# A change to a kernel

A Trainium2 kernel in Tile. Each change is traced through the code before it is run; then its result is given, and at the end why.

## The inputs

The reference program's inputs, by name, type and shape:

~~~text
x: float32 [4, 512, 512]
ctx_1024: float32 [4, 512, 256]
L0_xattn_Wq: float32 [128, 256]
L0_xattn_bq: float32 [128]
L0_xattn_Wk: float32 [128, 256]
L0_xattn_bk: float32 [128]
L0_ffn_ln1_w: float32 [512]
L0_ffn_ln2_w: float32 [512]
L0_ffn_wq: float32 [512, 2048]
L0_ffn_wk: float32 [512, 2048]
L0_ffn_wv: float32 [512, 2048]
L0_ffn_wo: float32 [2048, 512]
L0_ffn_gate_w: float32 [16, 512]
L0_ffn_eg_w: float32 [16, 352, 512]
L0_ffn_eu_w: float32 [16, 352, 512]
L0_ffn_ed_w: float32 [16, 512, 352]
L0_ffn_sg_w: float32 [704, 512]
L0_ffn_su_w: float32 [704, 512]
L0_ffn_sd_w: float32 [512, 704]
~~~

## The kernel

This version passes the check below. Parts that the changes do not touch are left out, as marked.

~~~python
import math
from contextlib import ExitStack
import concourse.bass as bass
import concourse.tile as tile
from concourse import mybir
from concourse.masks import make_identity
from concourse._compat import with_exitstack
F16 = mybir.dt.float16
F32 = mybir.dt.float32
I32 = mybir.dt.int32
U32 = mybir.dt.uint32
AF = mybir.ActivationFunctionType
ALU = mybir.AluOpType
AX = mybir.AxisListType
P = 128
B, S, D = 4, 512, 512
T = B * S
C = D // P
NT = S // P
CC = 256 // P
H, HD = 16, 128
G = 8
HG = H // G
GW = HG * HD
E, K, I = 16, 6, 352
SI = 704
G2 = 2 * I
IP = 3 * P
SR = SI - 5 * P
LB = T // P
CAP = 832
STEPS, DC = (3, 10), 32
CAPS = [CAP - DC * sum(r >= s for s in STEPS) for r in range(E)]
OFFS = [1 + sum(CAPS[:r]) for r in range(E + 1)]
FB = min(CAPS) // P
CUT = FB // 2 * P
CW = CAP - CUT
HB = 64
ON = 60
ROWS = E * T + 1
WS = 256.0
HS = 16.0
VS = 64.0
PS = 4096.0
GS = 8.0
LAG = 1
MLAG = 2
PSC = 1.0 / (HS * WS)
@with_exitstack
def xattn_moe_block_kernel(ctx: ExitStack, tc: tile.TileContext, x, xT, ctxT, wqkx, bqk, ln1, ln2,
                           wqk, wv, wo, gate, ew0, ew1, ed, sgu, sd, out, stop=None):
    nc = tc.nc
    const = ctx.enter_context(tc.tile_pool(name="const", bufs=1))
    hpool = ctx.enter_context(tc.tile_pool(name="hpool", bufs=4))
    dram = ctx.enter_context(tc.tile_pool(name="dram", bufs=1, space=bass.MemoryType.DRAM))
    psum = ctx.enter_context(tc.tile_pool(name="psum", bufs=1, space=bass.MemoryType.PSUM))
    NB = dict(a=3, s=3, w=2)
    def bank(tag, name):
        return psum.tile([P, 512], F32, tag=tag, name=name, bufs=NB[tag])
    pin = tc.keep_in_program_order
    def split(hi, lo, src, scale):
        return (nc.scalar.activation(hi, src, AF.Copy, scale=scale),
                nc.vector.scalar_tensor_tensor(lo, src, scale, hi, ALU.mult, ALU.subtract))
    def split1(hi, lo, src, eng=nc.vector):
        return (nc.scalar.activation(hi, src, AF.Copy),
                eng.tensor_tensor(lo, src, hi, ALU.subtract))
    def mm3(o, terms, start=True, stop=True, hold=None):
        n = len(terms)
        for j, (lh, ll, rh, rl) in enumerate(terms):
            ins = nc.tensor.matmul(o, lh, rh, start=start and j == 0, stop=False)
            if hold and j == 0:
                after(ins, hold)
            nc.tensor.matmul(o, lh, rl, start=False, stop=False)
            ins = nc.tensor.matmul(o, ll, rh, start=False, stop=stop and j == n - 1)
        return ins
    def flip(o, i):
        return nc.sync.dma_start_transpose(out=o, in_=i)
    def after(ins, first):
        tc.add_manual_dep(ins.ins, first.ins.name,
                          mybir.DependencyInfo(mybir.DependencyClass.NoSync, mybir.DependencyReason.DATA),
                          reason="order on the queue")
    mhalf = const.tile([P, NT], F32, name="mhalf")
    nc.vector.memset(mhalf, -0.5)
    def rsqrt(o, v, eps):
        n = o.shape[1]
        nc.vector.tensor_scalar(o, v, eps, None, ALU.add)
        return nc.gpsimd.tensor_tensor(o, o, mhalf[:, :n], ALU.pow)
    ident = const.tile([P, P], F32, name="ident")
    make_identity(nc, ident)
    tri = const.tile([P, P], F32, name="tri")
# ... lines 91 to 93 left out
    causal = const.tile([P, S], F32, name="causal")
    nc.vector.memset(causal, 0.0)
    nc.vector.tensor_scalar(causal[:, S - P:], tri, -1e9, None, ALU.mult)
    su = const.tile([P, P], F16, name="su")
    nc.vector.tensor_copy(su, tri)
    onesm = const.tile([P, P], F16, name="onesm")
    nc.vector.memset(onesm, 1.0)
    ioi = const.tile([P, E], I32, name="ioi")
    nc.gpsimd.iota(ioi, pattern=[[1, E]], base=0, channel_multiplier=0)
    ioe = const.tile([P, E], F32, name="ioe")
    nc.vector.tensor_copy(ioe, ioi)
    kp1 = const.tile([P, K], F32, name="kp1")
    nc.vector.tensor_scalar(kp1, ioe[:, :K], 1.0, None, ALU.add)
    ebase = const.tile([P, E], F32, name="ebase")
    nc.vector.tensor_scalar(ebase, ioe, float(T), 1.0, ALU.mult, ALU.add)
    iopi = const.tile([P, 1], I32, name="iopi")
    nc.gpsimd.iota(iopi, pattern=[[0, 1]], base=0, channel_multiplier=1)
    iop = const.tile([P, 1], F32, name="iop")
    nc.vector.tensor_copy(iop, iopi)
    hid_d = [dram.tile([P, NT, D], F32, name=f"hid_d{b}") for b in range(B)]
    x1_d = [dram.tile([P, NT, D], F32, name=f"x1_d{b}") for b in range(B)]
    wqk_d = [dram.tile([P, 2048], F16, name=f"wqk_d{h}") for h in range(H)]
    wv_d = [dram.tile([P, 8 * GW], F16, name=f"wv_d{g}") for g in range(G)]
    wo_d = [dram.tile([P, 2 * HG * D], F16, name=f"wo_d{g}") for g in range(G)]
    xs_d = dram.tile([ROWS, 2 * D], F16, name="xs_d")
    r_d = [dram.tile([P, NT, D], F32, name=f"r_d{b}") for b in range(B)]
    y_d = dram.tile([OFFS[E], D], F32, name="y_d")
    yo_d = dram.tile([ROWS, D], F32, name="yo_d")
    cw = const.tile([P, B * NT, K], F32, name="cw")
    tid = const.tile([P, B * NT, K], F32, name="tid")
    slot = const.tile([P, B * NT, K], F32, name="slot")
    slotu = const.tile([P, B * NT, K], U32, name="slotu")
    macc = const.tile([P, E], F16, tag="macc", name="macc0", bufs=3)
    nc.vector.memset(macc, 0.0)
    scat = []
    zz = {}
# ... lines 130 to 132 left out
    rp = rctx.enter_context(tc.tile_pool(name="rp", bufs=1, reuse_waits="tile"))
    h2ps = {}
    bctx = ctx.enter_context(ExitStack())
    def bpool(name, bufs=2, stack=None):
        return (stack or bctx).enter_context(tc.tile_pool(name=name, bufs=bufs, reuse_waits="tile"))
    actx = ctx.enter_context(ExitStack())
    ap_ = actx.enter_context(tc.tile_pool(name="ap", bufs=1, side="right", reuse_waits="tile"))
    at_ = actx.enter_context(tc.tile_pool(name="at", bufs=2, side="right", reuse_waits="tile"))
    asm = actx.enter_context(tc.tile_pool(name="asm", bufs=4, side="right", reuse_waits="tile"))
# ... lines 142 to 149 left out
    def feed(b):
        return nc.gpsimd if b > 1 else nc.sync
    def ctx_load(b):
        t = stg.tile([P, 1024], F32, tag="st", name="ct32").rearrange("p (c s) -> p c s", c=CC)
        feed(b).dma_start(t, ctxT[b])
        return t
    zero = causal[:, :S // 2].bitcast(F16)
    def warm(n, first=None):
        ps = bank("w", "warm")
        for _ in range(n):
            ins = nc.tensor.matmul(ps, onesm, zero, start=True, stop=True)
            if first:
                after(ins, first)
    warm(10)
    ct0 = ctx_load(0)
    wx32 = at_.tile([P, 2 * CC * P], F32, tag="f", name="wx32")
    nc.sync.dma_start(wx32, wqkx.rearrange("p a c d -> p (a c d)"))
    wxp = ap_.tile([P, 2, 2 * CC * P], F16, name="wxp")
    split(wxp[:, 0], wxp[:, 1], wx32, WS)
    bx = ap_.tile([P, 2], F32, name="bx")
    nc.sync.dma_start(bx, bqk)
    ln1b = ap_.tile([P, D], F32, name="ln1b")
    early_st, x2s = {}, {}
    def xattn(b):
        ct32 = ctx_load(b) if b else ct0
        def turned(j):
            t = (stg if b else wg).tile([P, 1024], F32, tag="st" if b else "wo", name="xT32")
            feed(b).dma_start(t, xT[b, j])
            return t
        if b == 0:
            xT32 = [turned(j) for j in range(2)]
        xt = (ap_ if b else x2p).tile([P, NT, D], F32, tag="xt" if b else "x2", name=f"xt{b}")
        feed(b).dma_start(xt, x[b].rearrange("(t p) d -> p t d", p=P))
        if b == 0:
            nc.sync.dma_start(ln1b, ln1.partition_broadcast(P))
            for nm, src in (("wqk0", wqk[0]), ("wv0", wv[0])):
                t = vp.tile([P, NT, 2, GW], F16, tag="vt", name=f"{nm}_st")
                early_st[nm] = t.rearrange("p t a d -> p (t a d)").bitcast(F32)
                nc.sync.dma_start(early_st[nm], src)
        ctp = ap_.tile([P, 2, CC, S], F16, tag="lnp", name="ctp")
        for j, ins in enumerate(split(ctp[:, 0], ctp[:, 1], ct32, HS)):
            if b == 1:
                after(ins, zz["calm"][j])
        spare = dict(pm=[(he, "pe3"), (xp, "h2"), (he, "pe3"), (xp, "x1t")],
                     pn=[(hq, "qk0"), (hq, "qk1"), (he, "pn3"), (rp, "h2p")], hh=[(he, "pn3"), (rp, "h2p")])
        spare.update(hu=spare["pm"], qf=spare["pm"])
        used = {}
        def tmp(nm, dt):
            n = 1024 if dt is F16 else S
            if b:
                return at_.tile([P, n], dt, tag="h" if dt is F16 else "f", name=nm)
            i = used[nm] = used.get(nm, -1) + 1
            pool, tag = spare[nm][i % len(spare[nm])]
            return pool.tile([P, n], dt, tag=tag, name=nm, bufs={"h2": 1, "x1t": 1, "h2p": 4}.get(tag))
        def pair(t):
            return t, t[:, :S], t[:, S:]
        def wide(nm):
            return (ap_ if b else ht).tile([P, 2 * C, S], F16, tag=nm if b else "pt", name=f"{nm}{b}")
        lnp = None if b else wide("lnp")
        ptp = wide("ptp")
        rs = asm.tile([P, NT], F32, name="rs4", bufs=2)
        nb = asm.tile([P, NT], F32, name="nb4", bufs=2)
        def stats():
            mv = asm.tile([P, NT, 2], F32, name="mvs", bufs=2)
            for m in range(NT):
                st = asm.tile([P, 6], F32, name="st")
                ins = nc.vector.bn_stats(st, xt[:, m, :])
                if b < 2:
                    after(ins, zz["hh", 0] if b else zz["sm", 0][1])
                nc.vector.bn_aggr(mv[:, m, :], st)
            ins = nc.vector.tensor_scalar(rs, mv[:, :, 1], 1e-5, PS * PS, ALU.add, ALU.mult)
# ... lines 221 to 226 left out
        def center(t):
            nc.gpsimd.tensor_scalar(xt[:, t, :], xt[:, t, :], nb[:, t:t + 1], None, ALU.add)
        def turn(j, t):
            hi, lo = (lnp[:, o + 2 * j:o + 2 * j + 2, :].rearrange("p c s -> p (c s)") for o in (0, C))
            ins = nc.scalar.activation(hi, t, AF.Copy)
            if b == 0:
                after(ins, zz["qf"])
            nc.gpsimd.tensor_tensor(lo, t, hi, ALU.subtract)
        qk = []
        for a in range(2):
            ps = bank("a", f"xq{b}_{a}")
            w0 = [a * CC * P + c * P for c in range(CC)]
            zz["xq"] = mm3(ps, [(wxp[:, 0, w0[c]:w0[c] + P], wxp[:, 1, w0[c]:w0[c] + P],
                      ctp[:, 0, c, :], ctp[:, 1, c, :]) for c in range(CC)],
                hold=zz["xm", 0, 3] if b == 1 and a >= 1 else None)
            t = ap_.tile([P, 2, S], F16, name=f"xqk{a}")
            qf = tmp("qf", F32)
            nc.scalar.activation(t[:, 0], ps, AF.Identity, bias=bx[:, a:a + 1], scale=PSC)
            zz["qf"] = nc.scalar.activation(qf, ps, AF.Identity, bias=bx[:, a:a + 1], scale=PSC)
            nc.vector.tensor_tensor(t[:, 1], qf, t[:, 0], ALU.subtract)
            qk.append(t)
        if b == 0:
            warm(8, zz["xq"])
# ... lines 250 to 254 left out
        for m in range(NT):
# ... lines 256 to 265 left out
            ps = bank("s", f"en{b}_{m}")
            last = mm3(ps, [(qk[0][:, 0, ml], qk[0][:, 1, ml], qk[1][:, 0], qk[1][:, 1])])
            nm = asm.tile([P, 1], F32, name="nm")
            ins = nc.vector.tensor_reduce(nm, ps, AX.X, ALU.max, negate=True)
            if b == 1:
                after(ins, zz["hh", 0])
            pm = tmp("pm", F32)
            sm = asm.tile([P, 1], F32, name="sm")
            nc.scalar.activation(pm, ps, AF.Exp, bias=nm, accum_out=sm)
            rc = asm.tile([P, 1], F32, name="rc")
            nc.vector.reciprocal(rc, sm)
            nc.vector.tensor_scalar(rc, rc, PS, None, ALU.mult)
            pn, hi, lo = pair(tmp("pn", F16))
            zz["sm", b] = split(hi, lo, pm, rc)
            zz["ptp", b] = flip(ptp[:, :, ml], pn)
            yield
        if b == 0:
            stats()
            after(nc.vector.tensor_scalar(ln1b, ln1b, HS, None, ALU.mult), zz["calm"][1])
            for t in range(NT):
                center(t)
            warm(22, last)
        if b < 2:
            x2s[b] = x2p.tile([P, NT, D], F32, tag="x2", name="x2")
        hT[b] = hpool.tile([P, 2 * C, S], F16, tag="hT", name=f"hT{b}")
        for t in range(NT):
            ps = bank("w", f"xm{b}_{t}")
            tl = slice(t * P, (t + 1) * P)
            xv = xt[:, t, :]
            zz["xm", b, t] = mm3(ps, [(lnp[:, c, tl], lnp[:, C + c, tl], ptp[:, c], ptp[:, C + c]) for c in range(C)])
            nc.vector.scalar_tensor_tensor(xv, ps, rs[:, t:t + 1], xv, ALU.mult, ALU.add)
            q = nc.gpsimd if b else nc.sync
            q.dma_start(x1_d[b][:, t, :], xv)
            st = asm.tile([P, 6], F32, name="st")
            nc.vector.bn_stats(st, xv)
            mv = asm.tile([P, 2], F32, name="mv")
            nc.vector.bn_aggr(mv, st)
            r2 = asm.tile([P, 2], F32, name="r2")
            nc.vector.tensor_scalar(r2[:, 0:1], mv[:, 1:2], 1e-5, None, ALU.add)
            nc.vector.tensor_scalar(r2[:, 1:2], mv[:, 1:2], 1.0 + 1e-6, 1e-11, ALU.mult, ALU.add)
            nc.gpsimd.tensor_tensor(r2, r2, mhalf[:, :2], ALU.pow)
            hu = tmp("hu", F32)
            nc.vector.scalar_tensor_tensor(hu, xv, mv[:, 0:1], ln1b, ALU.subtract, ALU.mult)
            yield
            nb = asm.tile([P, 1], F32, name="nb")
            nc.vector.scalar_tensor_tensor(nb, mv[:, 0:1], -1.0, r2[:, 0:1], ALU.mult, ALU.mult)
            hd = x2s[b][:, t] if b < 2 else tmp("hd", F32)
            nc.gpsimd.tensor_scalar(hd, xv, r2[:, 0:1], nb, ALU.mult, ALU.add)
            if b >= 2:
                q.dma_start(hid_d[b][:, t, :], hd)
            if stop == "A":
                nc.sync.dma_start(out[b, tl], hd)
            yield
            hh, hi, lo = pair(tmp("hh", F16))
            zz["hh", b] = split(hi, lo, hu, r2[:, 1:2])[1]
            zz["hT", b] = flip(hT[b][:, :, tl], hh)
            yield
    if stop == "A":
        for b in range(B):
            for _ in xattn(b):
                pass
        return
    bg = [xattn(b) for b in range(B)]
    def step(b, n=1):
        for _ in range(n):
            next(bg[b], None)
    step(0, 99)
    ln2b = const.tile([P, D], F32, name="ln2b")
    nc.sync.dma_start(ln2b, ln2.partition_broadcast(P))
    after(nc.vector.tensor_scalar(ln2b, ln2b, HS, None, ALU.mult), zz["calm"][1])
    zrow = xp.tile([1, D], F32, tag="x1t", name="zrow", bufs=1)
    nc.vector.memset(zrow, 0.0)
    nc.gpsimd.dma_start(y_d[0:1, :], zrow)
    nc.gpsimd.dma_start(yo_d[0:1, :], zrow)
    g32 = const.tile([P, C * E], F32, name="g32")
    nc.sync.dma_start(g32, gate)
    gtp = const.tile([P, 2, C, E], F16, name="gtp")
    gtf = gtp.rearrange("p a c e -> p a (c e)")
    for j, ins in enumerate(split(gtf[:, 0], gtf[:, 1], g32, WS)):
        after(ins, zz["calm"][j])
    step(1, 1 + 2 * NT)
    shx = {}
    def shared_pool():
        actx.close()
        sp = ctx.enter_context(tc.tile_pool(name="sp", bufs=1, side="right", reuse_waits="tile"))
        shx["p"] = ctx.enter_context(tc.tile_pool(name="ac0", bufs=1, side="right", reuse_waits="tile"))
        shw = shx["w"] = sp.tile([P, 2, C * 2 * SI], F16, name="shw")
        sdw = shx["d"] = sp.tile([P, 2, 6 * D], F16, name="sdw")
        for j in range(0, C * 2 * SI, 1024):
            pieces.append((shw[:, :, j:min(j + 1024, C * 2 * SI)], sgu[:, j:min(j + 1024, C * 2 * SI)]))
        for j in range(0, 6 * D, 1024):
            pieces.append((sdw[:, :, j:j + 1024], sd[:, j:j + 1024]))
    held, partner, seen, soon = {}, {}, set(), {}
    def wqk_of(b, h, behind=None):
        return fetch(b, h // HG, wp, "wqk", 1024, wqk[h], wqk_d[h], f"wqk{h}", behind)
    def wv_of(b, g, behind=None):
        return fetch(b, g, wg, "wv", C * GW, wv[g], wv_d[g], f"wv{g}", behind)
    def wo_of(b, g, behind=None):
        return fetch(b, g, wg, "wo", HG * D, wo[g], wo_d[g], f"wo{g}", behind)
    def fetch(b, g, pool, tag, n, src, scr, nm, behind=None):
        if behind and (nm not in seen or nm in soon):
            return
        if held.get(nm, (None,))[0] == (b, g):
            return None if behind else held.pop(nm)[1]
        w = soon.pop(nm, None)
        if w is None:
            w = pool.tile([P, 2, n], F16, tag=tag, name=f"{nm}_{b}")
            if nm in seen:
                ins = nc.scalar.dma_start(w.rearrange("p a n -> p (a n)"), scr)
                if behind:
                    after(ins, behind)
        if behind:
            soon[nm] = w
            return
        if (b, g) in partner:
            held[nm] = partner[b, g], w
        if nm in seen:
            return w
        seen.add(nm)
        first = nm in early_st
        if first:
            st_ = early_st[nm]
        else:
            st_ = stg.tile([P, 1024], F32, tag="st", name=f"{nm}_st")
            q = nc.sync if nm == "wqk1" else nc.gpsimd
            ins = q.dma_start(st_[:, :n], src)
            if nm == "wqk1":
                after(ins, zz["hT", 0])
        for j, ins in enumerate(split(w[:, 0], w[:, 1], st_[:, :n], WS)):
            if first:
                after(ins, zz["nb"] if j else zz["calm"][0])
        ins = (nc.sync if nm == "wqk0" else nc.gpsimd).dma_start(scr, w.rearrange("p a n -> p (a n)"))
        if nm != "wqk0":
            zz["pad"] = ins
        if nm == "wqk0":
            after(ins, zz["ptp", 0])
        return w
    pieces = []
    loaded = []
    def shared_weights():
        if loaded:
            dst, st_ = loaded.pop()
            for ins in split(dst[:, 0], dst[:, 1], st_, WS):
                pin(ins)
            if not pieces:
                nc.vector.tensor_copy(dst[SR:, 0, D:], dst[:SR, 1, D:])
        if pieces:
            dst, src = pieces.pop(0)
            n = src.shape[1]
            st_ = stg.tile([P, 1024], F32, tag="st", name="shst")[:, :n]
            pin(nc.gpsimd.dma_start(st_, src))
            loaded.append((dst, st_))
    mark = const.tile([1, 1], F16, name="mark")
    def pace(src):
        ins = nc.gpsimd.tensor_copy(mark, src)
        if "rrs" in zz:
            after(ins, zz["rrs"])
        for s in scats:
            after(ins, s)
        scats[:] = [ins]
    def scatter(n):
        while scat and n:
            tt, k = scat.pop(0)
            ins = nc.gpsimd.indirect_dma_start(
                out=xs_d, out_offset=bass.IndirectOffsetOnAxis(ap=slotu[:, tt, k:k + 1], axis=0),
                in_=h2ps[tt], in_offset=None)
            tc.declare_no_dep(ins.ins, group="scat", reason="the slots differ")
            tc.add_to_no_dep_group("scat", ins.ins)
            if scats:
                after(ins, scats[0])
            scats.append(ins)
            n -= 1
    scats = []
    def pad_rows(e):
        r = e * T + CAP + 1 - 3 * HB
        dst = xs_d[r:r + 3 * HB, :].rearrange("r d -> (r d)").rearrange("(p a n) -> p a n", p=P, a=2)
        src = causal[:, :S - P].bitcast(F16).unsqueeze(1).to_broadcast([P, 2, 2 * (S - P)])
        after(nc.gpsimd.dma_start(dst, src), zz["pad"])
    def route1(b, x2):
        ms = bsm.tile([P, NT], F32, name="rms")
        for t in range(NT):
            sq = (he.tile([P, D], F16, tag="pe1", name="rsq") if b == B - 1 else
                  xp.tile([P, D], F16, tag="h2", name="rsq", bufs=1))
            nc.scalar.activation(sq, x2[:, t, :], AF.Square, scale=1.0 / math.sqrt(D),
                                 accum_out=ms[:, t:t + 1])
        rr = bsm.tile([P, NT], F32, name="rrs")
        zz["rrs"] = rsqrt(rr, ms, 1e-6)
        h2T[b] = hpool.tile([P, 2 * C, S], F16, tag="hT", name=f"h2T{b}")
        for t in range(NT):
            tt = b * NT + t
            tl = slice(t * P, (t + 1) * P)
            h2 = (he.tile([P, D], F32, tag="pe3", name="h2") if b == B - 1 else
                  xp.tile([P, D], F32, tag="h2", name="h2", bufs=1))
            nc.vector.scalar_tensor_tensor(h2, x2[:, t, :], rr[:, t:t + 1], ln2b, ALU.mult, ALU.mult)
            h2p = h2ps[tt] = rp.tile([P, 2 * D], F16, tag="h2p", name="h2p", bufs=4)
            split1(h2p[:, :D], h2p[:, D:], h2, nc.vector if b == B - 1 else nc.gpsimd)
            zz["flip"] = flip(h2T[b][:, :, tl], h2p)
            if b < B - 1:
                rest.append((b, t, x2))
        if b == B - 1:
            pace(h2p[0:1, D:D + 1])
            for t, x1t in enumerate(x1s):
                after(nc.gpsimd.tensor_tensor(x1t, x1t, x2[:, t, :], ALU.add), scats[0])
                nc.gpsimd.dma_start(r_d[b][:, t, :], x1t)
    x1s = []
    def last_residual(b):
        for t, (pool, tag) in enumerate([(he, "pn3"), (he, "pn3"), (xp, "x1t"), (xp, "h2")]):
            x1t = pool.tile([P, D], F32, tag=tag, name="x1t", **({} if pool is he else dict(bufs=1)))
            nc.gpsimd.dma_start(x1t, x1_d[b][:, t, :])
            x1s.append(x1t)
    rest = []
    def rest_step():
        if rest:
            b, t, x2 = rest.pop(0)
            x1t = xp.tile([P, D], F32, tag="x1t", name="x1t", bufs=1)
            ins = nc.gpsimd.dma_start(x1t, x1_d[b][:, t, :])
            for s in scats[-1:]:
                after(ins, s)
            nc.gpsimd.tensor_tensor(x1t, x1t, x2[:, t, :], ALU.add)
            nc.gpsimd.dma_start(r_d[b][:, t, :], x1t)
    def route2(b):
        lg = bank("s", f"lg{b}")
        for t in range(NT):
            tl = slice(t * P, (t + 1) * P)
            n = 0
            for c in range(C):
                for a in range(2):
                    for e in range(2):
                        ins = nc.tensor.matmul(lg[:, t * E:(t + 1) * E], h2T[b][:, a * C + c, tl], gtp[:, e, c, :],
                                               start=n == 0, stop=n == 15)
                        if b == B - 1 and n == 0:
                            after(ins, zz["gu"])
                        n += 1
        bs = slice(b * NT, (b + 1) * NT)
        lgv = lg[:, :NT * E].rearrange("p (t e) -> p t e", e=E)
        mx = rp.tile([P, NT], F32, name="gmx", bufs=1)
        nc.vector.tensor_reduce(mx, lgv, AX.X, ALU.max)
        pr = rp.tile([P, NT, E], F32, name="gpr", bufs=1)
        nc.vector.tensor_tensor(pr, lgv, mx.unsqueeze(2).to_broadcast([P, NT, E]), ALU.subtract)
        zz["exp"] = nc.scalar.activation(pr, pr, AF.Exp, scale=PSC)
        sm = rp.tile([P, NT], F32, name="gsm", bufs=1)
        nc.vector.tensor_reduce(sm, pr, AX.X, ALU.add)
        rc = rp.tile([P, NT], F32, name="grc", bufs=1)
        nc.vector.reciprocal(rc, sm)
        nc.vector.tensor_tensor(pr, pr, rc.unsqueeze(2).to_broadcast([P, NT, E]), ALU.mult)
        v8 = rp.tile([P, NT, 8], F32, name="v8", bufs=1)
        i8 = rp.tile([P, NT, 8], U32, name="i8", bufs=1)
# ... lines 513 to 515 left out
        sv = rp.tile([P, NT], F32, name="gsv", bufs=1)
        nc.vector.tensor_reduce(sv, v8[:, :, :K], AX.X, ALU.add)
        rv = rp.tile([P, NT], F32, name="grv", bufs=1)
        nc.vector.reciprocal(rv, sv)
        ix = rp.tile([P, NT, K], F32, name="ix", bufs=1)
        nc.vector.tensor_copy(ix, i8[:, :, :K])
        oh = rp.tile([P, NT * K, E], F32, name="oh", bufs=1)
# ... lines 523 to 525 left out
        mf = rp.tile([P, NT, E], F32, name="mf", bufs=1)
        nc.vector.tensor_reduce(mf, oh.rearrange("p (t k) e -> p t e k", k=K), AX.X, ALU.add)
        mm = rp.tile([P, NT, E], F16, name="mm", bufs=1)
        nc.vector.tensor_copy(mm, mf)
        cs = mf
        for sft in (1, 2, 4, 8):
            nx = rp.tile([P, NT, E], F32, name="rcs", bufs=2)
# ... lines 533 to 537 left out
        zz[b] = oh, mm, cs, pr
    def route3(b):
# ... lines 540 to 543 left out
        for t in range(NT):
            o = rk[:, t * E:(t + 1) * E]
            ins = nc.tensor.matmul(o, su, mm[:, t, :], start=True, stop=False)
            if b == B - 1:
                after(ins, zz["gu"])
            nc.tensor.matmul(o, onesm, macc, start=False, stop=True)
            m2 = const.tile([P, E], F16, tag="macc", name=f"macc{b}_{t}", bufs=3)
            nc.gpsimd.tensor_tensor(m2, macc, mm[:, t, :], ALU.add)
            macc = m2
        rb = rp.tile([P, NT, E], F32, name="rb", bufs=1)
# ... lines 554 to 556 left out
        w4 = rp.tile([P, NT * K, E], F32, name="w4", bufs=1)
# ... lines 558 to 568 left out
        for t in range(NT):
            for k in range(K):
                scat.append((b * NT + t, k))
    vts, aos, qks, pts = {}, {}, {}, {}
    def values(b, g):
        hb = hT[b]
        wvt = wv_of(b, g).rearrange("p a (c d) -> p a c d", c=C)
        vt = vts[b, g] = vp.tile([P, NT, 2, GW], F16, tag="vt", name="vt")
        for t2 in range(0, NT, 2):
# ... lines 578 to 580 left out
            for t in range(t2, t2 + 2):
                tl = slice(t * P, (t + 1) * P)
                mm3(ps[:, t - t2], [(hb[:, c, tl], hb[:, C + c, tl], wvt[:, 0, c], wvt[:, 1, c])
                                    for c in range(C)])
            split(vt[:, t2:t2 + 2, 0], vt[:, t2:t2 + 2, 1], ps, VS * PSC)
    def queries(b, h):
        hb = hT[b]
        wt = wqk_of(b, h).rearrange("p l (a c d) -> p l a c d", a=2, c=C)
        qk = qks[b, h] = []
        pss = [bank("a", f"qk{b}_{h}_{a}") for a in range(2)]
        w = S // 2 if b == h == 0 else S
        for j in range(0, S, w):
# ... lines 593 to 597 left out
        for a, ps in enumerate(pss):
            t = hq.tile([P, 2, S], F16, tag=f"qk{a}", name=f"qkt{a}")
            zz["qk"] = split(t[:, 0], t[:, 1], ps, PSC * (4.0 / math.sqrt(HD) if a == 0 else 0.25))[0]
            qk.append(t)
    def scores(b, h):
        qk = qks[b, h]
        pt = pts[b, h] = ht.tile([P, 2 * NT, S], F16, tag="pt", name="pt")
        for t in range(NT):
# ... lines 606 to 611 left out
            if t == 0:
                low, ps = ps[:, P:], ps[:, :P]
            nc.tensor.matmul(ps[:, :w], qk[0][:, 0, tl], qk[1][:, 0, :w], start=True, stop=False)
            nc.tensor.matmul(ps[:, :w], qk[0][:, 0, tl], qk[1][:, 1, :w], start=False, stop=False)
            nc.tensor.matmul(ps[:, :w], qk[0][:, 1, tl], qk[1][:, 0, :w], start=False, stop=True)
            nm = bsm.tile([P, 1], F32, name="bnm")
            pe = he.tile([P, w], F32, tag=f"pe{t}", name=f"pe{t}")
            nc.vector.tensor_tensor_reduce(pe, ps[:, :w], causal[:, S - w:], -1.0, 3e38, ALU.add, ALU.min, nm)
            sm = bsm.tile([P, 1], F32, name="bsum")
            nc.scalar.activation(pe, pe, AF.Exp, bias=nm, scale=-1.0, accum_out=sm)
            rc = bsm.tile([P, 1], F32, name="brc")
            nc.vector.reciprocal(rc, sm)
            nc.vector.tensor_scalar(rc, rc, PS, None, ALU.mult)
            pn = he.tile([P, 2 * w], F16, tag=f"pn{t}", name=f"pn{t}")
            pv = pn.rearrange("p (k a q) -> p k a q", a=2, q=P)
            split(pv[:, :, 0], pv[:, :, 1], pe.rearrange("p (k q) -> p k q", q=P), rc)
            flip(pt[:, :2 * (t + 1), tl], pn)
    def attend(b, h):
        g, hh = divmod(h, HG)
        vt, pt = vts[b, g], pts[b, h]
        if hh == 0:
            aos[b, g] = vp.tile([P, HG, 2, S], F16, name="ao")
        ao = aos[b, g]
        pv = bank("w", f"av{b}_{h}")
        hl = slice(hh * HD, (hh + 1) * HD)
        for k in range(NT):
            mm3(pv[:, k * P:], [(vt[:, k, 0, hl], vt[:, k, 1, hl], pt[:, 2 * k, k * P:],
                                 pt[:, 2 * k + 1, k * P:])], start=k == 0, stop=k == NT - 1)
        zz["ao"] = split(ao[:, hh, 0], ao[:, hh, 1], pv, 1.0 / PS)[0]
    def project(b, g):
        if b not in x2s:
            x2s[b] = x2p.tile([P, NT, D], F32, tag="x2", name="x2")
            nc.gpsimd.dma_start(x2s[b], hid_d[b])
        ao, x2 = aos[b, g], x2s[b]
        wot = wo_of(b, g).rearrange("p a (c d) -> p a c d", c=HG)
        for t in range(NT):
            tl = slice(t * P, (t + 1) * P)
            ps = bank("w", f"wo{b}_{g}_{t}")
            mm3(ps, [(ao[:, j, 0, tl], ao[:, j, 1, tl], wot[:, 0, j], wot[:, 1, j]) for j in range(HG)])
            nc.vector.scalar_tensor_tensor(x2[:, t, :], ps, 1.0 / (VS * WS), x2[:, t, :], ALU.mult, ALU.add)
    accs = {}
    def residual(b):
        if b not in accs:
            pool = hpool if b else shx["p"]
            accs[b] = pool.tile([P, NT, D], F32, tag="hT", name=f"acc{b}")
            nc.sync.dma_start(accs[b], r_d[b])
        return accs[b]
    def gate_up(b, hid, tmp):
        shw = shx["w"]
        hs = []
        for ic in range(6):
            R = P if ic < 5 else SR
            if ic % 3 == 0:
                hs.append(hid().rearrange("p (i a s) -> p i a s", i=3, a=2))
            h = hs[-1][:, ic % 3]
            def proj(ps, a):
                o0 = ic * 8 * P + a * C * P
                zz["gu"] = mm3(ps, [(shw[:, 0, o0 + c * P:o0 + (c + 1) * P], shw[:, 1, o0 + c * P:o0 + (c + 1) * P],
                          h2T[b][:, c], h2T[b][:, C + c]) for c in range(C)])
# ... lines 671 to 685 left out
    def store(tt, acc):
        nc.sync.dma_start(out[tt // NT, (tt % NT) * P:(tt % NT + 1) * P, :], acc)
    def shared_down(b, hs, last=False, tick=lambda src: None):
        sdw = shx["d"]
# ... lines 690 to 700 left out
            tick(acc[0:1, t, 0:1])
    early = gate_up(0, lambda: ht.tile([P, 2 * NT, S], F16, tag="pt", name="hs0").rearrange("p k s -> p (k s)")[:, :6 * S],
                    lambda: stg.tile([P, 1024], F32, tag="st", name="sg0")[:, :S])
    NH = B * H
    path = [(0, 0), (0, 1)]
    for b in range(0, B, 2):
        path += [(b + i, g) for g in range(2, G) for i in range(2)]
        path += [(b + i, g) for g in range(2) for i in range(1, 3) if b + i < B]
    partner.update((p, q) for p, q in zip(path, path[1:]) if p[1] == q[1])
    heads = [(b, g * HG + j) for b, g in path for j in range(HG)]
    ends = [max(i for i, (b, _) in enumerate(heads) if b == j) + LAG + 1 for j in range(B)]
    opened = set()
    left = {b: G for b in range(B)}
    agenda = {}
    ready = []
    bring = iter([j for j in range(2, B) for _ in range(5 * NT + 1)])
    for n in range(NH + LAG + 1):
        if n < NH:
            b, h = heads[n]
            if b not in opened:
                opened.add(b)
                step(b, 99)
                if b == B - 1:
                    shared_pool()
            parts = [queries(b, h)]
            if h % HG == 0:
                parts.append(values(b, h // HG))
            if n == 0:
                parts.reverse()
                for p in parts:
                    next(p)
            for p in parts:
                for _ in p:
                    pass
            if n + HG < NH:
                b, h = heads[n + HG]
                wqk_of(b, h, zz["qk"])
                if h % HG == 0:
                    wv_of(b, h // HG, zz["qk"])
        m = n - LAG
        if n == NH:
            last_residual(B - 1)
        if n >= NH:
            for ic in range(3 * (n - NH), 3 * (n - NH) + 3):
                hs0 = next(early)
                if scat:
                    pace(hs0[ic // 3][0:1, ic % 3, 0, 0:1])
                    scatter(-(-len(scat) // (6 - ic)))
        if ready:
            b, g = ready.pop()
            project(b, g)
            left[b] -= 1
            if not left[b]:
                route1(b, x2s[b])
                agenda[n + 2] = agenda[n + 3] = b
                if stop == "B":
                    nc.sync.dma_start(out[b].rearrange("(t p) d -> p t d", p=P), x2s[b])
        if n < NH:
            scores(*heads[n])
        if 0 <= m < NH:
            b, h = heads[m]
            attend(b, h)
            if h % HG == HG - 1:
                ready.append((b, h // HG))
                wo_of(b, h // HG, zz["ao"])
        if n in agenda and n < NH:
            b = agenda[n]
            if n + 1 in agenda:
                route2(b)
            else:
                route3(b)
        if m > 0 and (rest or scat):
            pace(aos[heads[m - 1][0], heads[m - 1][1] // HG][0:1, heads[m - 1][1] % HG, 1, 0:1])
        rest_step()
        if scat and n < NH:
            scatter(-(-len(scat) // (min(x for x in ends if x > n) - n + (4 if n > NH - 3 else 0))))
        shared_weights()
        if H // 2 <= n < H // 2 + E:
            pad_rows(n - H // 2)
        if n < 6:
# ... lines 781 to 788 left out
    st2 = ctx.enter_context(tc.tile_pool(name="st2", bufs=2, side="right", reuse_waits="tile"))
    def up(b):
        return gate_up(b, lambda: st2.tile([P, 6 * S], F16, name="hs"), lambda: st2.tile([P, S], F32, name="sgt"))
    def drip(n, src):
        if scat:
            pace(src)
            scatter(n)
# ... lines 796 to 803 left out
    cnt = const.tile([P, E], F32, name="cnt")
    nc.vector.tensor_copy(cnt, cps[:, :E])
    key = rp.tile([P, E], F32, tag="gmx", name="key", bufs=1)
    nc.vector.scalar_tensor_tensor(key, cnt, float(E), ioe, ALU.mult, ALU.subtract)
    sq = rp.tile([P, E, E], F32, tag="w4", name="sq", bufs=1)
    nc.vector.tensor_tensor(sq, key.unsqueeze(1).to_broadcast([P, E, E]),
                            key.unsqueeze(2).to_broadcast([P, E, E]), ALU.is_gt)
    rank = const.tile([P, E], F32, name="rank")
# ... lines 812 to 815 left out
    whof = rp.tile([P, E], F32, tag="gsm", name="whof", bufs=1)
    nc.vector.tensor_reduce(whof, sq, AX.X, ALU.add)
    who = const.tile([1, E], I32, name="who")
    nc.vector.tensor_copy(who, whof[0:1, :])
    def shrink(o, r, n, t):
        nc.vector.tensor_scalar(o, r, float(STEPS[0]), float(-DC), ALU.is_ge, ALU.mult)
        for s_ in STEPS[1:]:
            nc.vector.tensor_scalar(t, r, float(s_), float(-DC), ALU.is_ge, ALU.mult)
            nc.vector.tensor_tensor(o, o, t, ALU.add)
        return o
# ... lines 826 to 828 left out
    residual(2)
    after(zz["exp"], zz["silu", 1, 1])
    rctx.close()
    xin = ctx.enter_context(tc.tile_pool(name="xin", bufs=3, reuse_waits="tile"))
    mw = ctx.enter_context(tc.tile_pool(name="mw", bufs=2, reuse_waits="tile"))
    mp = ctx.enter_context(tc.tile_pool(name="mp", bufs=2, reuse_waits="tile"))
    ms1 = ctx.enter_context(tc.tile_pool(name="ms1", bufs=1, reuse_waits="tile"))
    GA = G2 - HB
    NA = C * GA
    def part(dsts, src, n, order=None):
        st_ = mw.tile([P, IP * 4], F32, tag="est", name="est", bufs=3)
        src(st_[:, :n])
        o = 0
        for hi, lo in dsts:
            w = math.prod(hi.shape[1:])
            v = st_[:, o:o + w]
            if len(hi.shape) == 3:
                v = v.rearrange("p (a b) -> p a b", a=hi.shape[1])
            for j, ins in enumerate(split(hi, lo, v, WS)):
                if order == 0:
                    pin(ins)
                elif order == 1:
                    after(ins, zz["acc", 2] if j else zz["hs", 2][0])
            o += w
    def weights(load, order=None):
        wt = mw.tile([P, 2, NA], F16, name="wt")
        wb = mw.tile([P, C, 2, HB], F16, name="wb")
        dt = mw.tile([P, 2, 3 * D], F16, name="dt")
        for j in range(2):
            cl, ca = slice(j * 2, j * 2 + 2), slice(j * 2 * GA, (j + 1) * 2 * GA)
            part([(wt[:, 0, ca], wt[:, 1, ca]), (wb[:, cl, 0], wb[:, cl, 1])],
                 lambda o, j=j: load(o, (ew0, ew1)[j]), 2 * G2, order)
        part([(dt[:, 0], dt[:, 1])], lambda o: load(o, ed), 3 * D, order)
        return wt, wb, dt
    here = {}
    def seat(r):
        here[r] = nc.values_load(who[0:1, r:r + 1], engines=[mybir.EngineType.SP], min_val=0, max_val=E - 1)
    def ranked_weights(r):
        def load(dst, src):
            nc.sync.dma_start(dst, src[bass.ds(here[r] * P, P), :])
        return weights(load, r)
    NL = LB - FB
    thr = ms1.tile([P, NL], F32, name="thr")
    after(nc.vector.tensor_scalar(thr, ioe[:, FB:], float(P), None, ALU.mult), zz["hs", 1][1])
    cape, ct = (ms1.tile([P, E], F32, name=nm) for nm in ("cape", "capt"))
    nc.vector.tensor_scalar(cape, shrink(cape, rank, E, ct), float(CAP), None, ALU.add)
    gt = ms1.tile([P, E, NL], F32, name="gt")
# ... lines 876 to 878 left out
    mt = ms1.tile([P, E], F32, name="mt")
    nc.vector.tensor_reduce(mt, gt, AX.X, ALU.add)
    cs = mt
    for sft in (1, 2, 4, 8):
        nx = ms1.tile([P, E], F32, name=f"cs{sft}")
# ... lines 884 to 886 left out
    tot = ms1.tile([1, 1], I32, name="tot")
    nc.vector.tensor_copy(tot, cs[0:1, E - 1:E])
    fl = ms1.tile([P, E], F32, name="fl")
    nc.vector.tensor_scalar(fl, cs, iop, None, ALU.is_le)
    ex = ms1.tile([P, 1], F32, name="ex")
    nc.vector.tensor_reduce(ex, fl, AX.X, ALU.add)
    nc.vector.tensor_tensor(fl, fl, mt, ALU.mult)
    eb = ms1.tile([P, 1], F32, name="eb")
    nc.vector.tensor_reduce(eb, fl, AX.X, ALU.add)
    ri = ms1.tile([P, 1], F32, name="ri")
# ... lines 897 to 900 left out
    def spread(v, base, nm):
        dg = ms1.tile([P, P], F16, tag="dg", name=nm + "d")
        nc.vector.tensor_scalar(dg, ident, v, None, ALU.mult)
        wps = bank("s", nm + "p")
        nc.tensor.matmul(wps[:, :P], onesm, dg, start=True, stop=True)
        wf = ms1.tile([P, P], F32, tag="wf", name=nm + "f")
        nc.vector.tensor_scalar(wf, wps[:, :P], float(P), iop, ALU.mult, ALU.add)
        w = ms1.tile([P, P], U32, name=nm)
        nc.vector.tensor_scalar(w, wf, base, None, ALU.add)
        return w
# ... lines 911 to 913 left out
    def rows_in(e, h):
        lo, n = h * CUT, CAPS[e] - CUT if h else CUT
        t = xts[e, h] = xin.tile([P, 2 * C, n], F16, tag="xT", name="xT")
        flip(t, xs_d[bass.ds(here[e] * T + (1 + lo), n), :])
    seat(0)
    nxt = ranked_weights(0)
# ... lines 920 to 925 left out
    N = B * NT * K
    sf, tf = (v.rearrange("p t k -> p (t k)") for v in (slot, tid))
    rk, lt, rt, yr = (ms1.tile([P, N], F32, name=nm) for nm in ("rkk", "rlt", "rrt", "ryr"))
    yru = ms1.tile([P, B * NT, K], U32, name="yru")
    yrc = ms1.tile([P, B * NT, K], U32, name="yrc")
    nc.vector.scalar_tensor_tensor(rk, tf, -float(T), sf, ALU.mult, ALU.add)
    n = NT * K
    for b in range(B):
        oh = mp.tile([P, CW], F32, tag="sg", name="roh")[:, :n * E].rearrange("p (n e) -> p n e", e=E)
        ts = slice(b * n, (b + 1) * n)
        after(nc.vector.tensor_tensor(oh, tf[:, ts].unsqueeze(2).to_broadcast([P, n, E]),
                                      ioe.unsqueeze(1).to_broadcast([P, n, E]), ALU.is_equal), zz["hs", 1][1])
        nc.vector.tensor_tensor(oh, oh, rank.unsqueeze(1).to_broadcast([P, n, E]), ALU.mult)
# ... lines 939 to 943 left out
    cc = mp.tile([P, CW], F32, tag="sg", name="rcc")[:, :N]
    ct2 = mp.tile([P, CW], F32, tag="hf", name="rct")[:, :N]
# ... lines 946 to 950 left out
    ng, m8 = (ms1.tile([P, B * NT, 8], F32, name=nm) for nm in ("yng", "ym8"))
    after(nc.vector.memset(ng, -1e6), zz["hs", 1][1])
    yv = yr.rearrange("p (t k) -> p t k", k=K)
    nc.vector.tensor_scalar(ng[:, :, :K], yv, -1.0, None, ALU.mult)
# ... lines 955 to 958 left out
    cws = ms1.tile([P, B * NT, K], F32, name="cws")
    for b in range(B):
        eq = mp.tile([P, CW], F32, tag="sg", name="req")[:, :n * K].rearrange("p (t j k) -> p t j k", j=K, k=K)
# ... lines 962 to 966 left out
    RI = (P, P, I - 2 * P)
    pend = []
    count = [0]
    def gate_up_rows(wt, wb, xT, w, half, tick=lambda: None):
# ... lines 971 to 973 left out
        hT = mp.tile([P, 3, 2 * CW], F16, name="hT_e")
        m = w - half
        def cut(ic, R, hf):
            nc.scalar.activation(hT[:R, ic, :w], hf, AF.Copy)
            nc.vector.tensor_tensor(hT[:R, ic, w + half:2 * w], hf[:, :m], hT[:R, ic, :m], ALU.subtract)
            if half:
                nc.vector.tensor_tensor(hT[:R, ic, w:w + half], hf[:, m:], hT[:R, ic, m:w], ALU.subtract)
        for ic in range(2):
# ... lines 982 to 986 left out
            sg = mp.tile([P, CW], F32, name="sg")[:, :w]
            nc.scalar.activation(sg, pg, AF.Silu, scale=PSC)
            hf = mp.tile([P, CW], F32, name="hf")[:, :w]
# ... lines 990 to 1000 left out
        M, Q = P // 2, P // 4
        hf = mp.tile([P, CW], F32, name="hf")[:, :w]
        sa = mp.tile([P, CW], F32, name="sg")[:, :w]
        nc.scalar.activation(sa[M:], pa[:M], AF.Silu, scale=PSC)
        nc.vector.scalar_tensor_tensor(hf[:M], pa[M:], GS * PSC, sa[M:], ALU.mult, ALU.mult)
        sb = mp.tile([P, D], F32, tag="sb", name="sb")[:, :w]
# ... lines 1007 to 1013 left out
    def down_rows(dt, hT, lo, n, ll, put):
        ps = bank("s", f"y{lo}")
        yt = mp.tile([P, D], F32, name="yt")
        if n == P:
            mm3(ps, [(hT[:R, ic, lo:lo + P], hT[:R, ic, ll:ll + P],
                      dt[:R, 0, ic * D:(ic + 1) * D], dt[:R, 1, ic * D:(ic + 1) * D]) for ic, R in enumerate(RI)])
            nc.scalar.activation(yt, ps, AF.Copy, scale=1.0 / (GS * WS))
        else:
            for ic, R in enumerate(RI):
                for a in range(2):
                    nc.tensor.matmul(ps[:2 * n], hT[:R, ic, lo:lo + 2 * n], dt[:R, a, ic * D:(ic + 1) * D],
                                     start=ic == a == 0, stop=ic == 2 and a == 1)
            y2 = mp.tile([P, D], F32, tag="sb", name="y2")
            nc.scalar.activation(y2[:n], ps[n:2 * n], AF.Copy, scale=1.0 / (GS * WS))
            nc.vector.scalar_tensor_tensor(yt[:n], ps[:n], 1.0 / (GS * WS), y2[:n], ALU.mult, ALU.add)
        put(yt[:n])
    def flush(tick=lambda: None):
        while pend:
            down_rows(*pend.pop(0))
            tick()
    def expert(wd, e):
        wt, wb, dt = wd
        def put(r):
            return lambda yt: nc.sync.dma_start(y_d[r:r + yt.shape[0], :], yt)
        for h in range(2):
            w = CAPS[e] - CUT if h else CUT
            half = w % P
            hT = gate_up_rows(wt, wb, xts.pop((e, h)), w, half, tick)
            flush(tick)
            for lo in range(0, w, P):
                pend.append((dt, hT, lo, min(P, w - lo), w + half + lo, put(OFFS[e] + h * CUT + lo)))
            yield
    def extra(o):
        def load(dst, src):
            nc.gpsimd.indirect_dma_start(out=dst, out_offset=None, in_=src,
                                         in_offset=bass.IndirectOffsetOnAxis(ap=wix[:, o:o + 1], axis=0))
        wt, wb, dt = weights(load)
        xg = mp.tile([P, 2 * D], F16, name="xg", bufs=1)
        nc.gpsimd.indirect_dma_start(out=xg, out_offset=None, in_=xs_d,
                                     in_offset=bass.IndirectOffsetOnAxis(ap=xix[:, o:o + 1], axis=0))
        xT = xin.tile([P, 2 * C, P], F16, tag="xT", name="xTo")
        flip(xT, xg)
        hT = gate_up_rows(wt, wb, xT, P, 0)
        def put(yt):
            nc.gpsimd.indirect_dma_start(out=yo_d, out_offset=bass.IndirectOffsetOnAxis(ap=xix[:, o:o + 1], axis=0),
                                         in_=yt, in_offset=None)
# ... lines 1060 to 1064 left out
    def place():
        i = ring["n"] % ring["w"]
        if i == 0:
            ring["t"] = ring["new"]()
        ring["n"] += 1
        return ring["t"][:, i]
    def lookahead(new, w, keep):
        ring.update(n=0, w=w, new=new, keep=keep)
    def gather():
        k, idx, wgt, src, tt = todo.pop(0)
        yg = place()
        nc.gpsimd.indirect_dma_start(out=yg, out_offset=None, in_=src,
                                     in_offset=bass.IndirectOffsetOnAxis(ap=idx[:, tt, k:k + 1], axis=0))
        gathered.append((k, tt, wgt, yg))
        add(ring["keep"])
    def add(keep):
        while len(gathered) > keep:
            k, tt, wgt, yg = gathered.pop(0)
            acc = residual(tt // NT)[:, tt % NT]
            pin(nc.vector.scalar_tensor_tensor(acc, yg, wgt[:, tt, k:k + 1], acc, ALU.mult, ALU.add))
            if k == K - 1 and tt not in late:
                store(tt, acc)
    def gather_all(keep=None):
        while todo:
            gather()
        if keep is not None:
            add(keep)
    def want(k, idx, wgt, src):
        todo.extend((k, idx, wgt, src, tt) for tt in range(B * NT))
    def tick():
        left = ring["steps"]
        ring["steps"] = max(left - 1, 1)
        for _ in range(-(-len(todo) // left)):
            gather()
    lookahead(lambda: st2.tile([P, 3, D], F32, tag="hs", name="yg"), 3, 4)
    ring["steps"] = 1
    for e in range(E):
        wd = nxt
        for h, _ in enumerate(expert(wd, e)):
            if h == 0 and e > E - K:
                gather_all()
                want(e - (E - K) - 1, yrc, cws, y_d[:OFFS[e], :])
# ... lines 1107 to 1114 left out
    lookahead(lambda: xin.tile([P, 3, D], F32, tag="xT", name="yg"), 3, 7)
# ... lines 1116 to 1131 left out
def _pc(a, n):
    return a.reshape(n, 128, -1).transpose(1, 0, 2)
def host_layout(i):
# ... lines 1135 to 1155 left out
    r["ew0"], r["ew1"] = np.concatenate([egu[..., :G2 - 64].reshape(2, E * P, -1),
                                         egu[..., G2 - 64:].reshape(2, E * P, -1)], 2)
    ed = np.pad(g("ed_w").transpose(0, 2, 1), ((0, 0), (0, IP - I), (0, 0)))
    r["ed"] = ed.reshape(E, 3, P, D).transpose(0, 2, 1, 3).reshape(E * P, 3 * D)
    sg, su = (_pc(g(n).T, C) for n in ("sg_w", "su_w"))
    cols = [w[:, :, j * P:(j + 1) * P].reshape(P, C * P) for j in range(5) for w in (sg, su)]
    cols.append(np.concatenate([sg[:, :, 5 * P:], su[:, :, 5 * P:]], 2).reshape(P, C * P))
    r["sgu"] = np.concatenate(cols, 1)
    r["sd"] = _pc(np.pad(g("sd_w").T, ((0, 6 * P - SI), (0, 0))), 6).reshape(P, 6 * D)
    return {k: np.ascontiguousarray(v) for k, v in r.items()}
_OUTS = [((B, S, D), "float32")]
def kernel(**inputs):
# ... lines 1168 to 1174 left out
    for name, a in host_layout(inputs).items():
        arrays[f"in_{name}_dram"] = a
        args.append(nc.dram_tensor(f"in_{name}_dram", a.shape, _mybir.dt.from_np(a.dtype), kind="ExternalInput").ap())
    for i, (shape, dtype) in enumerate(_OUTS):
        dt = _mybir.dt.from_np(_np.dtype(dtype))
        args.append(nc.dram_tensor(f"out_{i}_dram", shape, dt, kind="ExternalOutput").ap())
# ... lines 1181 to 1185 left out
~~~

## The check

Each version is built for the chip and then run in the instruction-level simulator with its race detector on. The run must end, and the outputs must be finite and agree with the reference within bounds. A version can fail by a data race, a semaphore race, a deadlock, NaN or inf, wrong values, a read of memory that it has not written, or a refusal by the build. The simulator fills memory that was never written with NaN and refuses most reads of bytes that still belong to an earlier tile. Tile gives a tile its slot at its first write; tiles of one tag take their slots in the order in which the code first writes them, while other ready work may be reordered; a deadlock over slots is found when the kernel is built.

## Change 1, to the kernel above

~~~diff
--- before.py
+++ after.py
@@ -294,8 +294,8 @@
             xv = xt[:, t, :]
             zz["xm", b, t] = mm3(ps, [(lnp[:, c, tl], lnp[:, C + c, tl], ptp[:, c], ptp[:, C + c]) for c in range(C)])
             nc.vector.scalar_tensor_tensor(xv, ps, rs[:, t:t + 1], xv, ALU.mult, ALU.add)
-            q = nc.gpsimd if b else nc.sync
-            q.dma_start(x1_d[b][:, t, :], xv)
+            if b == 0:
+                nc.sync.dma_start(x1_d[b][:, t, :], xv)
             st = asm.tile([P, 6], F32, name="st")
             nc.vector.bn_stats(st, xv)
             mv = asm.tile([P, 2], F32, name="mv")
@@ -312,12 +312,14 @@
             hd = x2s[b][:, t] if b < 2 else tmp("hd", F32)
             nc.gpsimd.tensor_scalar(hd, xv, r2[:, 0:1], nb, ALU.mult, ALU.add)
             if b >= 2:
-                q.dma_start(hid_d[b][:, t, :], hd)
+                nc.gpsimd.dma_start(hid_d[b][:, t, :], hd)
             if stop == "A":
                 nc.sync.dma_start(out[b, tl], hd)
             yield
             hh, hi, lo = pair(tmp("hh", F16))
-            zz["hh", b] = split(hi, lo, hu, r2[:, 1:2])[1]
+            first, zz["hh", b] = split(hi, lo, hu, r2[:, 1:2])
+            if b:
+                after(nc.scalar.dma_start(x1_d[b][:, t, :], xv), first)
             zz["hT", b] = flip(hT[b][:, :, tl], hh)
             yield
     if stop == "A":
@@ -388,18 +390,22 @@
         else:
             st_ = stg.tile([P, 1024], F32, tag="st", name=f"{nm}_st")
             q = nc.sync if nm == "wqk1" else nc.gpsimd
-            ins = q.dma_start(st_[:, :n], src)
+            zz["pad"] = ins = q.dma_start(st_[:, :n], src)
             if nm == "wqk1":
                 after(ins, zz["hT", 0])
         for j, ins in enumerate(split(w[:, 0], w[:, 1], st_[:, :n], WS)):
             if first:
                 after(ins, zz["nb"] if j else zz["calm"][0])
-        ins = (nc.sync if nm == "wqk0" else nc.gpsimd).dma_start(scr, w.rearrange("p a n -> p (a n)"))
-        if nm != "wqk0":
-            zz["pad"] = ins
         if nm == "wqk0":
-            after(ins, zz["ptp", 0])
+            after(nc.sync.dma_start(scr, w.rearrange("p a n -> p (a n)")), zz["ptp", 0])
+        else:
+            unsaved.append((scr, w, zz["n"]))
         return w
+    unsaved = []
+    def save(behind):
+        if unsaved and unsaved[0][2] < zz["n"]:
+            scr, w, _ = unsaved.pop(0)
+            after(nc.scalar.dma_start(scr, w.rearrange("p a n -> p (a n)")), behind)
     pieces = []
     loaded = []
     def shared_weights():
@@ -715,6 +721,7 @@
     ready = []
     bring = iter([j for j in range(2, B) for _ in range(5 * NT + 1)])
     for n in range(NH + LAG + 1):
+        zz["n"] = n
         if n < NH:
             b, h = heads[n]
             if b not in opened:
@@ -732,6 +739,7 @@
             for p in parts:
                 for _ in p:
                     pass
+            save(zz["qk"])
             if n + HG < NH:
                 b, h = heads[n + HG]
                 wqk_of(b, h, zz["qk"])
@@ -760,6 +768,7 @@
         if 0 <= m < NH:
             b, h = heads[m]
             attend(b, h)
+            save(zz["ao"])
             if h % HG == HG - 1:
                 ready.append((b, h // HG))
                 wo_of(b, h // HG, zz["ao"])
~~~

### Trace

1. The hunks, in the diff's order.
 - Hunk 1 (`xattn`, x1 store): for `b == 0` the store of `xv` to `x1_d` stays on `nc.sync`. For `b >= 1` the gpsimd store at this place goes, and the name `q` goes with it.
 - Hunk 2 (`xattn`, later segment): the `hid_d` store names `nc.gpsimd` directly. `split(hi, lo, hu, ...)` is unpacked into `first` and `zz["hh", b]`. For `b >= 1` a scalar-queue DMA writes `x1_d[b][:, t, :]` from `xv`, after `first`.
 - Hunk 3 (`fetch`): `zz["pad"]` becomes the staging load. The scratch store of all weights but `wqk0` is put in `unsaved` with `zz["n"]`, and `save` issues it on the scalar queue.
 - Hunks 4 to 6 (main loop): `zz["n"] = n`, `save(zz["qk"])` after the parts, `save(zz["ao"])` after `attend`.
 Buffers touched: `xt` (tag "xt", one slot), weight tiles of tags "wqk", "wv", "wo", DRAM tiles `x1_d`, `wqk_d`, `wv_d`, `wo_d`. No PSUM bank and no shape changes.

2. Names. Is `q` still read in `xattn`? Its only later printed use was `q.dma_start(hid_d...)`, now rewritten, and the left-out lines of `xattn` precede its old definition. `first` in `xattn` is local; `warm` has its own parameter, and `fetch` has its own `first = nm in early_st`. Is `zz["n"]` set before `fetch` reads it? Printed callers of `fetch` run through `queries`, `values`, `project` and the prefetch lines, all inside the loop whose first line is `zz["n"] = n`. `unsaved = []` and `def save` run before the loop. The key "n" collides with no printed key. Closed.

3. Order handles. `split` returns `(nc.scalar.activation(...), nc.vector.scalar_tensor_tensor(...))`. So `first` is a ScalarE instruction, and `zz["hh", b]` is still the vector one, as the `[1]` was. `zz["qk"]` and `zz["ao"]` take index `[0]`, also ScalarE. Every new `after` therefore ties a scalar-queue DMA to an earlier scalar instruction, with no edge against program order. `zz["qk"]` is assigned in `queries` before `save(zz["qk"])`, because all parts are run out first. `zz["ao"]` is set inside `attend` just before its `save`.

4. `xv` over the longer life. Writers: the load of `xt`, `center` or the like, and `scalar_tensor_tensor(xv, ps, rs..., xv, ...)`. After that `bn_stats`, `hu` and `hd` only read `xv`; `hd` goes to `x2s` or a `tmp` tile. So moving the store two yields later sends the same bytes. Does the vector write reach the DMA? It is an ordinary tile dependency, which receives a semaphore; the NoSync edge is additional and replaces nothing.

5. Slot of `xt`. `ap_` has `bufs=1`, so the load of `xt2` waits for the last `x1_d[1]` store. Could `xt2` be first written earlier in the code than that store? `bg` generators run in sequence: `step(1, 1 + 2 * NT)` before the loop, and `step(b, 99)` at n = 6, when `heads[6]` is `(1, 4)`. `bring` starts with 2; its call site is not printed (the body under `if n < 6:` is left out), so the start of generator 2 cannot be placed exactly. The old code already had `hd` and `hu` reading `xv` of the same tile; the new store is one yield past `hd`, in the same generator. An interleaving that broke the new order would have to start generator 2 between generator 1's last two segments. Nothing printed does so. For 3 against 2 the `bring` list exhausts 2 first, 21 steps against at least 16 printed yields. `actx.close()` follows `step(3, 99)`, hence follows all stores.

6. Readers of `x1_d`. `rest_step` and `last_residual` load it on gpsimd, after `route1(b)` or at n = 64, far behind the stores in code order. The writer is now a scalar DMA and the reader a gpsimd DMA. The Trainium skill's DMA page says queue position does not order two DMAs and that only the completion semaphore does. `x1_d` is a tile of a pool, so the write-read pair is tracked and gets that wait, across queues too. Closed.

7. The weight saves, by hand. `path` begins (0,0), (0,1), (0,2), (1,2), (0,3), (1,3); `HG` is 2.
 - n = 0: `wqk0` is stored at once on sync, `wv0` appended with 0. `save` compares 0 < 0 and does nothing.
 - n = 1: append `wqk1`; the first save takes `wv0`; the second sees 1 < 1, nothing.
 - n = 2: append `wqk2`, `wv1`; `wqk1` saved.
 - n = 3: append `wqk3`; save `wqk2`; `project(0,0)` appends `wo0`; the attend save takes `wv1`.
 - n = 4: append `wqk4`, `wv2`; save `wqk3`, then `wo0`.
 - n = 5: append `wqk5`; save `wqk4`; `project(0,1)` appends `wo1`; save `wv2`.
 - n = 6: nothing new, partner (1,2) uses `held`; save `wqk5`, `wo1`.
 - n = 7: `wo2` appended; n = 8 appends `wqk6`, `wv3` and saves `wo2`.
 - Group 7: heads 24 and 25, `wo7` appended at n = 27, saved at n = 28. The list then stays empty.

8. Do the delayed reads block a slot? Bufs of `wp` and `wg` are left out, so test small values. Tag "wqk" needs two live tiles for a held pair. With two slots: `wqk2` (n = 2) follows `wqk0`, stored at n = 0. `wqk3` (n = 3) follows `wqk1`, saved at n = 2. `wqk4` (n = 4) follows `wqk2`, saved at n = 3. `wqk5` (n = 5) follows `wqk3`, saved at n = 4. `wqk6` (n = 8) and `wqk7` (n = 9) follow tiles saved at n = 5 and n = 6. Tag "wv" with even one slot: `wv1` at n = 2 after a save at 1, `wv2` at n = 4 after a save at 3, `wv3` at n = 8 after a save at 5. Tag "wo" likewise: writes at 3, 5, 7, 11; saves at 4, 6, 8. Every save precedes, in code order, the first write needing its slot, so no slot cycle forms.

9. Is scratch read before it is written? A reload needs `nm in seen` and no `held` match. During the first sweep (1,g) matches `held` and returns at once: at n = 4 the prefetch of `heads[6]` is `wqk4` for (1,2), held since that same n. `wo_of(0, g, zz["ao"])` returns because the name is unseen. The first reload is at n = 26, `heads[28]` = (1, 0): `wqk0` and `wv0`, stored at n = 0 and n = 1. `wo0` reloads at n = 30, saved at 4. Each DRAM tile is written whole, `[P, 2n]`, in the same layout as before. Closed for NaN as well.

10. `zz["pad"]`. `pad_rows` runs from n = 8. By then the latest load is that of `wv3`, on gpsimd; the sync-issued `wqk1` load was overwritten at n = 2. The edge therefore stays on one queue. It was only an issue-order hint; the pad's writes to `xs_d` remain tracked against the later scatters. Any use of `zz["pad"]` in left-out lines is not visible.

11. New neighbours on the scalar queue. The saves are plain copies with no cast, SBUF to DRAM, legal for a hardware-generated DMA. Plain DMAs beside the sync transposes are safe: the Trainium skill restricts transpose streams against each other and says a transpose next to ordinary DMAs needs nothing. Each save waits on splits one head old, and the `x1_d` store waits on a vector write made two yields before. No scalar instruction ahead of them depends on them, so the queue advances.

12. Weighing. No fault was found on any schedule. The riskiest new access is the late read of a weight tile by `save`. It closes on `unsaved[0][2] < zz["n"]` with two saves per head, which empties each entry before its slot is wanted. What remains is the unseen bufs and the unprinted `bring` site. The forecast is a pass.

Verdict before the run: it passes the check (chance of passing: 87 in 100).

### Result

The version passed the check. It also gave the right result on a Trainium2 chip.

## Why change 1 passed

A near version produced NaN or inf:

~~~text
NonfiniteError: wo_d7_134 has 262144 nan elements, 100%
~~~

From that version to this one:

~~~diff
--- before.py
+++ after.py
@@ -400,10 +400,10 @@
             after(nc.sync.dma_start(scr, w.rearrange("p a n -> p (a n)")), zz["ptp", 0])
         else:
-            unsaved.append((scr, w))
+            unsaved.append((scr, w, zz["n"]))
         return w
     unsaved = []
-    def save(behind, keep):
-        if len(unsaved) > keep:
-            scr, w = unsaved.pop(0)
+    def save(behind):
+        if unsaved and unsaved[0][2] < zz["n"]:
+            scr, w, _ = unsaved.pop(0)
             after(nc.scalar.dma_start(scr, w.rearrange("p a n -> p (a n)")), behind)
     pieces = []
@@ -722,4 +722,5 @@
     bring = iter([j for j in range(2, B) for _ in range(5 * NT + 1)])
     for n in range(NH + LAG + 1):
+        zz["n"] = n
         if n < NH:
             b, h = heads[n]
@@ -739,5 +740,5 @@
                 for _ in p:
                     pass
-            save(zz["qk"], len(parts))
+            save(zz["qk"])
             if n + HG < NH:
                 b, h = heads[n + HG]
@@ -768,5 +769,5 @@
             b, h = heads[m]
             attend(b, h)
-            save(zz["ao"], 1)
+            save(zz["ao"])
             if h % HG == HG - 1:
                 ready.append((b, h // HG))
~~~

The easiest place to break was the delayed scratch store. `fetch` only queues it, and a weight seen before is later reloaded from `scr`, so every queued entry must be stored before that reload.

`if unsaved and unsaved[0][2] < zz["n"]:` secures this. The test is on age, so an entry is eligible at the next head without any new append. With two `save` calls per head, the last entry, `wo7`, is appended by `project(0, 7)` at n = 27 and stored at n = 28. No weight is new after that. Its first reload is the `wo_of(b, h // HG, zz["ao"])` prefetch for (2, 7) at n = 58.

The near version tested `len(unsaved) > keep`, with `keep` equal to `len(parts)` (1 or 2) or 1, so one entry always stayed behind. Nothing followed `wo7`, so that entry was `wo7`, and `wo_d7` was never written. The message fits: `wo_d7_134` is 100% NaN, and 262144 is 128 × 2048, the whole tile `[P, 2 * HG * D]`. The reading instruction is not named; the reload on the scalar queue is likely. The rule comes from the code and the check: DRAM that was never written holds NaN.

The near version on a chip was not run; its reload would take whatever bytes `wo_d7` held.

The trace in hindsight. The forecast was right. Step 7 decided it: it followed the list to its end, with `wo7` "appended at n = 27, saved at n = 28", the entry the near version lost. Step 9 checked stores before reloads but stopped at `wo0` at n = 30; the `wo7` reload at n = 58 follows from the same count. Step 5 left the `bring` call site open because its lines are left out, and step 8 tried small slot counts because the bufs of `wp` and `wg` are left out. The pass settles that neither caused a build deadlock or a simulator failure, and the chip gave the right result in its run.

To carry over. When stores are moved from their producer into a queue that is drained later, follow the queue past the last append: check that the drain test still lets the final entry out before its first reload.
